# A change to a kernel

A Trainium2 kernel in Tile. Each change is traced through the code before it is run; then its result is given, and at the end why.

## The inputs

From the reference program:

~~~python
kernel_name = 'mk_adaln_ffn_d1_seqx_r4_f74301'
_drawn_inputs = setup_inputs
def setup_inputs(seed: int=0):
    np.random.seed(seed)
    _w = jnp.asarray
    def _rec_inputs():
        import jax
        import jax.numpy as jnp
        _rk = jax.random.key(seed)
        x = -1.394e-06 + 0.9999 * jax.random.normal(jax.random.fold_in(_rk, 1), (16, 256, 512), jnp.float32)
        _lenS = 256 - jax.random.randint(jax.random.fold_in(_rk, 7), (16,), 0, max(1, 256 // 4) + 1, jnp.int32)
        _lenS2 = 256 - jax.random.randint(jax.random.fold_in(_rk, 8), (16,), 0, max(1, 256 // 4) + 1, jnp.int32)
        cond_2048 = -0.00499425 + 1.0058 * jax.random.normal(jax.random.fold_in(_rk, 11), (16, 512), jnp.float32)
        return (x, cond_2048)
    x, cond_2048 = _rec_inputs()
    def _L0_cond_setup():
        import jax, jax.numpy as jnp
        import numpy as np
        B, T, D = (16, 128, 512)
        key = jax.random.key(seed)
        k0, k1, k2, k3 = jax.random.split(key, 4)
        scale = 1.0 / np.sqrt(D)
        return {'initial_state': jax.random.normal(k0, (B, D), jnp.float32), 'inputs': jax.random.normal(k1, (B, T, D), jnp.float32), 'W_ih': jax.random.normal(k2, (D, 3 * D), jnp.float32) * scale, 'W_hh': jax.random.normal(k3, (D, 3 * D), jnp.float32) * scale, 'b_ih': jnp.zeros((3 * D,), jnp.float32), 'b_hh': jnp.zeros((3 * D,), jnp.float32)}
    _L0_cond_all = _L0_cond_setup()
    _L0_cond_in = {k: v for k, v in _L0_cond_all.items() if k in ('W_ih', 'W_hh', 'b_ih', 'b_hh')}
    del _L0_cond_all
    def _L0_ffn_setup():
        import jax, jax.numpy as jnp
        import numpy as np
        IN_F, OUT_F = (512, 512)
        N_EXPERTS, RANK, TOP_K = (8, 128, 2)
        key = jax.random.key(seed)
        k_x, k_r, k_a, k_b = jax.random.split(key, 4)
        hidden_states = jax.random.normal(k_x, (4, 1024, IN_F), dtype=jnp.float32)
        router_w = jax.random.normal(k_r, (IN_F, N_EXPERTS), dtype=jnp.float32) * IN_F ** (-0.5)
        Wa = jax.random.normal(k_a, (N_EXPERTS, IN_F, RANK), dtype=jnp.float32) * IN_F ** (-0.5)
        Wb = jax.random.normal(k_b, (N_EXPERTS, RANK, OUT_F), dtype=jnp.float32) * RANK ** (-0.5)
        return {'hidden_states': hidden_states, 'router_w': router_w, 'Wa': Wa, 'Wb': Wb}
    _L0_ffn_all = _L0_ffn_setup()
    _L0_ffn_in = {k: v for k, v in _L0_ffn_all.items() if k in ('router_w', 'Wa', 'Wb')}
    del _L0_ffn_all
    return {'x': x, 'cond_2048': cond_2048, 'L0_cond_W_ih': _L0_cond_in['W_ih'], 'L0_cond_W_hh': _L0_cond_in['W_hh'], 'L0_cond_b_ih': _L0_cond_in['b_ih'], 'L0_cond_b_hh': _L0_cond_in['b_hh'], 'L0_ffn_router_w': _L0_ffn_in['router_w'], 'L0_ffn_Wa': _L0_ffn_in['Wa'], 'L0_ffn_Wb': _L0_ffn_in['Wb']}
def setup_inputs(seed=0):
    import zlib
    import numpy as np
    out = dict(_drawn_inputs(seed))
    spreads = {'L0_cond_b_ih': (0.0, 0.1), 'L0_cond_b_hh': (0.0, 0.1)}
    factors = {}
    for name, (base, spread) in spreads.items():
        noise = np.random.default_rng([zlib.crc32(name.encode()), seed]).standard_normal(out[name].shape)
        drawn = base * np.exp(spread * noise) if base else spread * noise
        out[name] = jnp.asarray(drawn.astype(out[name].dtype))
    for name, factor in factors.items():
        out[name] = (out[name] * factor).astype(out[name].dtype)
    return out
~~~

## The kernel

This version passes the check below. Lines that stand in the diff are not repeated here, as marked.

~~~python
from contextlib import ExitStack
import concourse.bass as bass
import concourse.tile as tile
from concourse import mybir
from concourse.masks import make_identity, make_upper_triangular
from concourse._compat import with_exitstack
FP = mybir.dt.float32
I32 = mybir.dt.int32
SYNC = mybir.DependencyInfo(
    mybir.DependencyClass.Sync, mybir.DependencyReason.DATA
)
AF = mybir.ActivationFunctionType
ALU = mybir.AluOpType
AX = mybir.AxisListType
PSUM = bass.MemoryType.PSUM
P = 128
TS = 8
# ... lines 18 to 23 stand in the diff
    tc: tile.TileContext,
    x: bass.AP,
    cond: bass.AP,
    w_ih: bass.AP,
    w_hh: bass.AP,
    b_ih: bass.AP,
    b_hh: bass.AP,
    router_w: bass.AP,
    wa: bass.AP,
    wb: bass.AP,
# ... lines 34 to 39 stand in the diff
    NQ = P // 32
    NB = T // TS
    NM = TS // 2
    G = 3 * D
    HE = E // 2
    const = ctx.enter_context(tc.tile_pool(name="const", bufs=1))
    xp = ctx.enter_context(tc.tile_pool(name="xp", bufs=3))
    xtp = ctx.enter_context(tc.tile_pool(name="xtp", bufs=3))
    stp = ctx.enter_context(tc.tile_pool(name="stp", bufs=3))
    rwp = ctx.enter_context(tc.tile_pool(name="rwp", bufs=2))
    chk = ctx.enter_context(tc.tile_pool(name="chk", bufs=2))
    slb = ctx.enter_context(tc.tile_pool(name="slb", bufs=3))
    dram = ctx.enter_context(
        tc.tile_pool(name="dram", bufs=2, space=bass.MemoryType.DRAM)
    )
    dramc = ctx.enter_context(
        tc.tile_pool(name="dramc", bufs=1, space=bass.MemoryType.DRAM)
    )
    moe = ctx.enter_context(tc.tile_pool(name="moe", bufs=2))
    ps_g = ctx.enter_context(tc.tile_pool(name="ps_g", bufs=1, space=PSUM))
    ps_b = ctx.enter_context(tc.tile_pool(name="ps_b", bufs=4, space=PSUM))
    ps_r = ctx.enter_context(tc.tile_pool(name="ps_r", bufs=1, space=PSUM))
    def big(name):
        return ps_b.tile([P, 512], FP, tag="big", name=name)
    xs = {}
    def load_x(i):
        xt = xp.tile([P, NM, P], FP, tag="x", name=f"x_{i}")
# ... lines 67 to 82 stand in the diff
    bhh = const.tile([P, 2, P], FP, name="bhh")
    for j in range(NJ):
# ... lines 85 to 175 stand in the diff
        gates.append(g)
# ... lines 177 to 193 stand in the diff
                lhsT=xts[m][:, q, :],
                rhs=wih[:, q, :].rearrange("p (g j d) -> p g j d", g=3, j=NJ)[
                    :, :, j, :
                ],
                start=False,
                stop=(q == NQ - 1),
                skip_group_check=True,
# ... lines 201 to 232 stand in the diff
            self.n_slabs = (2 * P * k + (P - 1) * E) // P
# ... lines 234 to 241 stand in the diff
            self.scatters, self.loads = [], []
        def ranks(self):
# ... lines 244 to 299 stand in the diff
            self.t8, self.first, self.sv = t8, first, sv
# ... lines 301 to 340 stand in the diff
                    in_offset=None,
                    bounds_check=SM * P - 1,
                    oob_is_err=False,
                ).ins
                key = f"scatter_{self.c}"
                if self.scatters:
                    tc.declare_no_dep(ins, group=key, reason="different slots")
                tc.add_to_no_dep_group(key, ins)
                for name in x_users[self.c % 2]:
                    tc.add_manual_dep(ins, name, SYNC, reason="slots")
                self.scatters.append(ins.name)
        def tables(self):
            k = self.k
            PE = [[] for _ in range(6)] + [[("ranks",)]]
            AFTER = [[] for _ in range(7)]
            AFTER[6] = [("places",), ("fetch", 0), ("fetch", 1)]
            AFTER.append([("experts",)] + [("scatter", 0), ("scatter", 1)])
            for n in range(2, k, 2):
                AFTER[-1] += [("fetch", m) for m in (n, n + 1) if m < k]
                AFTER.append([("scatter", m) for m in (n, n + 1) if m < k])
            PE += [[] for _ in range(len(AFTER) - len(PE))]
            self.PE, self.AFTER = PE, AFTER
    class Route:
        def __init__(self, i, hist, rows, chunk, k):
            self.i, self.hist, self.rows = i, hist, rows
            self.chunk, self.k = chunk, k
        def keep(self):
            hd = dram.tile([B, TS, D], FP, tag="H", bufs=14, name=f"H_{self.i}")
# ... lines 369 to 388 stand in the diff
                )
            self.rt = rt
# ... lines 391 to 416 stand in the diff
            [("fetch",), ("soft0",)],
            [],
            [("norm",)],
            [("soft1",)],
            [("soft2",)],
        ]
    class Slab:
        def __init__(self, chunk, n):
            self.chunk, self.n = chunk, n
            self.name = f"{chunk.c}_{n}"
        def load(self):
# ... lines 428 to 434 stand in the diff
                    ),
                ).ins
                for name in ch.scatters:
                    tc.add_manual_dep(ins, name, SYNC, reason="slots")
# ... lines 439 to 451 stand in the diff
                    in_offset=bass.IndirectOffsetOnAxis(
                        ap=ch.wrow[:, n : n + 1], axis=0
                    ),
                    bounds_check=E * P - 1,
                    oob_is_err=False,
# ... lines 457 to 463 stand in the diff
        def down(self):
            ps = big(f"at_ps_{self.name}")
# ... lines 466 to 484 stand in the diff
            self.ps = ps
# ... lines 486 to 506 stand in the diff
                    in_offset=bass.IndirectOffsetOnAxis(
                        ap=ix[:, self.k : self.k + 1], axis=0
                    ),
                    bounds_check=ch.n_slabs * P - 1,
                    oob_is_err=False,
                )
                self.y.append(y)
        def add(self, n):
# ... lines 515 to 528 stand in the diff
            self.ps = {}
        def prep(self):
# ... lines 531 to 555 stand in the diff
            self.rt = rt
# ... lines 557 to 565 stand in the diff
        def soft3(self):
            i = self.i
            mask = moe.tile([P, E], FP, tag="mask", name=f"mask_b{i}")
            self.cb = moe.tile([P, E], FP, tag="cb", name=f"cb_b{i}")
            top2(i, self.ex, self.sm, mask, self.cb)
            self.a = moe.tile([P, E, R], FP, tag="a", bufs=1, name=f"a_{i}")
            self.aT = moe.tile([P, E, P], FP, tag="aT", bufs=1, name=f"aT_{i}")
        def down(self, s, q):
            if q == 0:
# ... lines 575 to 581 stand in the diff
                        "p e r -> p (e r)"
                    ),
                    start=(q == 0),
                    stop=(q == NQ - 1),
# ... lines 586 to 592 stand in the diff
            )
# ... lines 594 to 605 stand in the diff
        def up(self, e):
            if e == 0:
# ... lines 608 to 614 stand in the diff
                    start=(e == 0),
                    stop=(e == E - 1),
                )
# ... lines 618 to 625 stand in the diff
            [("down", 0, 0), ("down", 0, 1)],
            [("down", 0, 2), ("down", 0, 3)],
            [("down", 1, 0), ("down", 1, 1)],
            [("down", 1, 2), ("down", 1, 3), ("trans", 0)],
            [("trans", 1), ("up", 0), ("up", 1)],
            [("up", 2), ("up", 3)],
            [("up", 4), ("up", 5)],
            [("up", 6), ("up", 7)],
        ]
        AFTER = [
            [("prep",)],
            [("soft1",)],
            [("soft2",)],
            [("soft3",)],
            [("scale", 0)],
            [("evict", 0), ("scale", 1)],
            [("evict", 1)],
            [],
            [],
            [("store",)],
        ]
    def h_in(hist, t):
        return hist[:, t, :, 0:32] if t % 2 == 0 else hist[:, t, :, 16:48]
    def step(i, t, hT, hrow, rows):
# ... lines 650 to 656 stand in the diff
                    lhsT=hT[:, q, :],
                    rhs=whh[:, q, :].rearrange("p (g j d) -> p g j d", g=3, j=NJ)[
                        :, :, j, :
                    ],
                    start=False,
                    stop=(q == NQ - 1),
# ... lines 663 to 705 stand in the diff
    starts = {}
    end = 0
    ends = []
    for k in CHUNKS:
        end += k * TS
        ends.append(end)
    ready = [e + LAG for e in ends]
    until = ready[1:] + [ready[-1] + TS * CHUNKS[-1]]
    slabs = [(2 * P * k + (P - 1) * E) // P for k in CHUNKS]
    def at_step(n, make):
        starts.setdefault(n, []).append(make)
    chunks = []
    for c, k in enumerate(CHUNKS):
        at_step(ends[c] - k * TS, lambda c=c, k=k: chunks.append(Chunk(c, k)))
        for n in range(slabs[c]):
            at_step(
                ready[c] + n * (until[c] - ready[c]) // slabs[c],
                lambda c=c, n=n: agents.append(Slab(chunks[c], n)),
# ... lines 724 to 730 stand in the diff
            )
    def advance(phase):
        for g in agents:
            if phase == 0:
                g.age = getattr(g, "age", -1) + 1
            for what, *args in (g.PE, g.AFTER)[phase][g.age]:
# ... lines 737 to 748 stand in the diff
            now += 1
            m = i * NM + t // 2
            hT = step(i, t, hT, hrow, rows)
            if m + 1 < T // 2:
                for q in (0, 1) if t % 2 == 0 else (2, 3):
                    gate_in(m + 1, q)
            advance(0)
            hrow = back(hT, f"h_{i}_{t}")
            advance(1)
            if t % 2 == 0:
# ... lines 759 to 764 stand in the diff
            agents.append(Route(i, hists[i % 3], rows, ch, k))
            if k == ch.k - 1:
                ch.tables()
                agents.append(ch)
        else:
            agents.append(Moe(i, hists[i % 3]))
    while agents or starts:
        for make in starts.pop(now, []):
            make()
        now += 1
        advance(0)
        advance(1)
_INS = [
    "x",
    "cond_2048",
    "L0_cond_W_ih",
    "L0_cond_W_hh",
    "L0_cond_b_ih",
    "L0_cond_b_hh",
    "L0_ffn_router_w",
    "L0_ffn_Wa",
    "L0_ffn_Wb",
]
_OUTS = [((16, 256, 512), "float32")]
def kernel(**inputs):
    import numpy as _np
    import concourse.bacc as _bacc
    import concourse.tile as _tile
    from concourse import mybir as _mybir
    from concourse.bass_utils import run_bass_kernel_spmd as _run
    nc = _bacc.Bacc("TRN2", target_bir_lowering=False, num_devices=1)
    arrays, args = {}, []
    for name in _INS:
        a = _np.ascontiguousarray(inputs[name])
        arrays[f"in_{name}_dram"] = a
        args.append(
            nc.dram_tensor(
                f"in_{name}_dram", a.shape, _mybir.dt.from_np(a.dtype), kind="ExternalInput"
            ).ap()
        )
    for i, (shape, dtype) in enumerate(_OUTS):
        dt = _mybir.dt.from_np(_np.dtype(dtype))
        args.append(nc.dram_tensor(f"out_{i}_dram", shape, dt, kind="ExternalOutput").ap())
    with _tile.TileContext(nc) as tc:
        gru_moe_kernel(tc, *args)
    r = _run(nc, [arrays], core_ids=[0])
    got = tuple(r.results[0][f"out_{i}_dram"] for i in range(len(_OUTS)))
    return got[0]
~~~

## The check

Each version is built for the chip and then run in the instruction-level simulator with its race detector on. The run must end, and the outputs must be finite and agree with the reference within bounds. A version can fail by a data race, a semaphore race, a deadlock, NaN or inf, wrong values, a read of memory that it has not written, or a refusal by the build. The simulator fills memory that was never written with NaN and refuses most reads of bytes that still belong to an earlier tile. Tile gives a tile its slot at its first write; tiles of one tag take their slots in the order in which the code first writes them, while other ready work may be reordered; a deadlock over slots is found when the kernel is built.

## Change 1, to the kernel above

~~~diff
--- before.py
+++ after.py
@@ -18,6 +18,14 @@
 NG = 3
 CHUNKS = [6, 9, 7, 4, 2]
 LAG = 11
+class Pinned:
+    def __init__(self, tc, engine):
+        self.tc, self.engine = tc, engine
+    def __getattr__(self, op):
+        call = getattr(self.engine, op)
+        def pinned(*args, **kwargs):
+            return self.tc.keep_in_program_order(call(*args, **kwargs))
+        return pinned
 @with_exitstack
 def gru_moe_kernel(
     ctx: ExitStack,
@@ -34,6 +42,8 @@
     out: bass.AP,
 ):
     nc = tc.nc
+    pe, dve, act = (Pinned(tc, e) for e in (nc.tensor, nc.vector, nc.scalar))
+    pool, sp = (Pinned(tc, e) for e in (nc.gpsimd, nc.sync))
     B, T, D = x.shape
     E, _, R = wa.shape
     NJ = D // P
@@ -67,16 +77,16 @@
         for j in range(NJ):
             for s in range(2):
                 p0 = 32 * j + 16 * s
-                nc.sync.dma_start(
+                sp.dma_start(
                     xt[p0 : p0 + B],
                     x[:, i * TS + s : (i + 1) * TS : 2, j * P : (j + 1) * P],
                 )
         xs[i] = xt
     load_x(0)
     h0 = const.tile([P, P], FP, name="h0")
-    nc.vector.memset(h0, 0.0)
+    dve.memset(h0, 0.0)
     for j in range(NJ):
-        nc.scalar.dma_start(
+        act.dma_start(
             h0[32 * j + 16 : 32 * j + 32, :], cond[:, j * P : (j + 1) * P]
         )
     bias = const.tile([P, 4, P], FP, name="bias")
@@ -85,91 +95,90 @@
         q32 = slice(32 * j, 32 * j + 32)
         bi = b_ih.rearrange("(g j d) -> j g d", g=3, j=NJ)[j]
         bh = b_hh.rearrange("(g j d) -> j g d", g=3, j=NJ)[j]
-        nc.scalar.dma_start(bias[q32, 1:4, :], bi[None].broadcast_to([32, 3, P]))
-        nc.scalar.dma_start(bhh[q32], bh[None, 0:2].broadcast_to([32, 2, P]))
-        nc.scalar.dma_start(bias[q32, 0:1, :], bh[None, 2:3].broadcast_to([32, 1, P]))
-    nc.vector.tensor_add(bias[:, 1:3, :], bias[:, 1:3, :], bhh)
+        act.dma_start(bias[q32, 1:4, :], bi[None].broadcast_to([32, 3, P]))
+        act.dma_start(bhh[q32], bh[None, 0:2].broadcast_to([32, 2, P]))
+        act.dma_start(bias[q32, 0:1, :], bh[None, 2:3].broadcast_to([32, 1, P]))
     wih = const.tile([P, NQ, G], FP, name="wih")
     for j in range(NJ):
-        nc.sync.dma_start(
+        sp.dma_start(
             wih[32 * j : 32 * j + 32, :, :],
             w_ih[j * P : (j + 1) * P, :].rearrange("(q c) n -> c q n", c=32),
         )
     whh = const.tile([P, NQ, G], FP, name="whh")
     for j in range(NJ):
         src = w_hh[j * P : (j + 1) * P, :].rearrange("(q c) n -> c q n", c=32)
-        nc.sync.dma_start(whh[32 * j : 32 * j + 32, :, D:G], src[:, :, 0 : 2 * D])
-        nc.sync.dma_start(whh[32 * j : 32 * j + 32, :, 0:D], src[:, :, 2 * D : G])
+        sp.dma_start(whh[32 * j : 32 * j + 32, :, D:G], src[:, :, 0 : 2 * D])
+        sp.dma_start(whh[32 * j : 32 * j + 32, :, 0:D], src[:, :, 2 * D : G])
     load_x(1)
     wr_sb = const.tile([P, NQ, E], FP, name="wr_sb")
     wa_sb = const.tile([P, NQ, E, R], FP, name="wa_sb")
     for j in range(NJ):
-        nc.sync.dma_start(
+        sp.dma_start(
             wr_sb[32 * j : 32 * j + 32, :, :],
             router_w[j * P : (j + 1) * P, :].rearrange("(q c) e -> c q e", c=32),
         )
         for q in range(NQ):
             d0 = j * P + q * 32
-            nc.sync.dma_start(
+            sp.dma_start(
                 wa_sb[32 * j : 32 * j + 32, q, :, :],
                 wa[:, d0 : d0 + 32, :].rearrange("e c r -> c e r"),
             )
     wb_sb = const.tile([P, E, D], FP, name="wb_sb")
-    nc.sync.dma_start(wb_sb, wb.rearrange("e r f -> r e f"))
+    sp.dma_start(wb_sb, wb.rearrange("e r f -> r e f"))
     wa_rows = dramc.tile([E * P, NQ * R], FP, name="wa_rows")
     for e in range(E):
-        nc.sync.dma_start(
+        sp.dma_start(
             wa_rows[e * P : (e + 1) * P, :].rearrange("p (q r) -> p q r", q=NQ),
             wa_sb[:, :, e, :],
         )
     wb_rows = wb.rearrange("e r f -> (e r) f")
     zero = const.tile([P, 512], FP, name="zero")
-    nc.gpsimd.memset(zero, 0.0)
+    pool.memset(zero, 0.0)
     ones = const.tile([P, 1], FP, name="ones")
-    nc.gpsimd.memset(ones, 1.0)
+    pool.memset(ones, 1.0)
     half = const.tile([P, 1], FP, name="half")
-    nc.gpsimd.memset(half, 0.5)
+    pool.memset(half, 0.5)
     ident = const.tile([P, P], FP, name="ident")
     make_identity(nc, ident)
     upper = const.tile([P, P], FP, name="upper")
     make_upper_triangular(nc, upper, val=1.0, diag=False)
     ones_sq = const.tile([P, P], FP, name="ones_sq")
-    nc.gpsimd.memset(ones_sq, 1.0)
+    pool.memset(ones_sq, 1.0)
     KM = max(CHUNKS)
     SM = max((2 * P * k + (P - 1) * E) // P for k in CHUNKS)
     pages = const.tile([P, KM], FP, name="pages")
     for k in range(KM):
-        nc.gpsimd.memset(pages[:, k : k + 1], float(P * k))
+        pool.memset(pages[:, k : k + 1], float(P * k))
     count = const.tile([P, SM], FP, name="count")
     for k in range(SM):
-        nc.gpsimd.memset(count[:, k : k + 1], float(k))
+        pool.memset(count[:, k : k + 1], float(k))
     before = const.tile([P, E, E], FP, name="before")
-    nc.gpsimd.memset(before, 0.0)
+    pool.memset(before, 0.0)
     for e in range(1, E):
-        nc.gpsimd.memset(before[:, e, 0:e], 1.0)
+        pool.memset(before[:, e, 0:e], 1.0)
     x_slots, x_users = [], []
     for n in range(2):
         xd = dramc.tile([SM * P, D], FP, name=f"x_slots_{n}")
-        fill = nc.sync.dma_start(
+        fill = sp.dma_start(
             xd.rearrange("(p k) f -> p k f", p=P),
             zero[:, None, :].broadcast_to([P, SM, D]),
         ).ins
         x_slots.append(xd)
         x_users.append([fill.name])
     pidx_i = const.tile([P, 1], I32, name="pidx_i")
-    nc.gpsimd.iota(pidx_i, pattern=[[0, 1]], base=0, channel_multiplier=1)
+    pool.iota(pidx_i, pattern=[[0, 1]], base=0, channel_multiplier=1)
     pidx = const.tile([P, 1], FP, name="pidx")
-    nc.gpsimd.tensor_copy(pidx, pidx_i)
+    pool.tensor_copy(pidx, pidx_i)
     hists = []
     for n in range(3):
         hist = const.tile([P, TS, NQ, 48], FP, name=f"hist_{n}")
-        nc.gpsimd.memset(hist, 0.0)
+        pool.memset(hist, 0.0)
         hists.append(hist)
     gates = []
     for n in range(NG):
         g = ps_g.tile([P, 512], FP, name=f"g_{n}")
         for j in range(NJ):
-            nc.tensor.matmul(
+            pe.matmul(
                 g[32 * j : 32 * j + 32, :], lhsT=zero[:, 0:32], rhs=zero,
                 start=True, stop=True,
             )
@@ -177,17 +186,17 @@
     xts = {}
     def seed(m):
         if m < T // 2:
-            nc.scalar.copy(gates[m % NG], bias.rearrange("p g d -> p (g d)"))
+            act.copy(gates[m % NG], bias.rearrange("p g d -> p (g d)"))
     def trans_x(m):
         if m < T // 2:
             xt = xtp.tile([P, NQ, 32], FP, tag="xT", name=f"xT_{m}")
-            nc.vector.transpose(
+            dve.transpose(
                 xt.rearrange("p q c -> p (q c)"), xs[m // NM][:, m % NM, :]
             )
             xts[m] = xt
     def gate_in(m, q):
         for j in range(NJ):
-            nc.tensor.matmul(
+            pe.matmul(
                 gates[m % NG][32 * j : 32 * j + 32, P:512].rearrange(
                     "p (g d) -> p g d", g=3
                 ),
@@ -201,32 +210,32 @@
             )
     def softmax(i, lg, nrm):
         rn = moe.tile([P, 1], FP, tag="rn", name=f"rn_{i}")
-        nc.vector.tensor_scalar_max(rn, nrm, 1e-12)
-        nc.vector.reciprocal(rn, rn)
+        dve.tensor_scalar_max(rn, nrm, 1e-12)
+        dve.reciprocal(rn, rn)
         ls = moe.tile([P, E], FP, tag="ls", name=f"ls_{i}")
-        nc.vector.tensor_scalar_mul(ls, lg[:, 0:E], rn)
+        dve.tensor_scalar_mul(ls, lg[:, 0:E], rn)
         mx = moe.tile([P, 1], FP, tag="mx", name=f"mx_{i}")
-        nc.vector.reduce_max(mx, ls, axis=AX.X)
-        nc.vector.tensor_scalar_mul(mx, mx, -1.0)
+        dve.reduce_max(mx, ls, axis=AX.X)
+        dve.tensor_scalar_mul(mx, mx, -1.0)
         ex = moe.tile([P, E], FP, tag="ex", name=f"ex_{i}")
         sm = moe.tile([P, 1], FP, tag="sm", name=f"sm_{i}")
-        nc.scalar.activation(ex, ls, AF.Exp, bias=mx, accum_out=sm)
+        act.activation(ex, ls, AF.Exp, bias=mx, accum_out=sm)
         return ex, sm
     def top2(i, ex, sm, mask, cb):
         pr = moe.tile([P, 14], FP, tag="pr", name=f"pr_{i}")
-        nc.gpsimd.memset(pr[:, E:14], 2.0)
+        pool.memset(pr[:, E:14], 2.0)
         rs = moe.tile([P, 1], FP, tag="rs", name=f"rs_{i}")
-        nc.vector.reciprocal(rs, sm)
-        nc.vector.tensor_scalar_mul(pr[:, 0:E], ex, rs)
+        dve.reciprocal(rs, sm)
+        dve.tensor_scalar_mul(pr[:, 0:E], ex, rs)
         m8 = moe.tile([P, 8], FP, tag="m8", name=f"m8_{i}")
-        nc.vector.max(m8, pr)
+        dve.max(m8, pr)
         rp = moe.tile([P, 14], FP, tag="rp", name=f"rp_{i}")
-        nc.vector.match_replace(rp, m8, pr, -1.0)
+        dve.match_replace(rp, m8, pr, -1.0)
         s2 = moe.tile([P, 1], FP, tag="s2", name=f"s2_{i}")
-        nc.vector.tensor_add(s2, m8[:, 6:7], m8[:, 7:8])
-        nc.vector.reciprocal(s2, s2)
-        nc.vector.tensor_scalar(mask, rp[:, 0:E], 0.0, None, ALU.is_lt)
-        nc.vector.scalar_tensor_tensor(cb, pr[:, 0:E], s2, mask, ALU.mult, ALU.mult)
+        dve.tensor_add(s2, m8[:, 6:7], m8[:, 7:8])
+        dve.reciprocal(s2, s2)
+        dve.tensor_scalar(mask, rp[:, 0:E], 0.0, None, ALU.is_lt)
+        dve.scalar_tensor_tensor(cb, pr[:, 0:E], s2, mask, ALU.mult, ALU.mult)
     class Chunk:
         def __init__(self, c, k):
             self.c, self.k = c, k
@@ -234,8 +243,8 @@
             self.mask = chk.tile([P, KM + 1, E], FP, tag="mask", name=f"mask_{c}")
             self.pre = chk.tile([P, KM + 1, E], FP, tag="pre", name=f"pre_{c}")
             self.cb = chk.tile([P, KM, E], FP, tag="cb", name=f"cb_{c}")
-            nc.gpsimd.memset(self.pre[:, 0, :], 0.0)
-            nc.gpsimd.memset(self.mask[:, k, :], 0.0)
+            pool.memset(self.pre[:, 0, :], 0.0)
+            pool.memset(self.mask[:, k, :], 0.0)
             self.x = x_slots[c % 2]
             self.y = dramc.tile([self.n_slabs * P, D], FP, name=f"y_slots_{c}")
             self.rows = []
@@ -244,56 +253,56 @@
             c, k = self.c, self.k
             ps = ps_r.tile([P, 512], FP, tag="rt", name=f"rank_{c}")
             n = k * E
-            nc.tensor.matmul(
+            pe.matmul(
                 ps[:, 0 : n + E], lhsT=ones_sq,
                 rhs=self.pre[:, 0 : k + 1, :].rearrange("p k e -> p (k e)"),
                 start=True, stop=False,
             )
-            nc.tensor.matmul(
+            pe.matmul(
                 ps[:, 0 : n + E], lhsT=upper,
                 rhs=self.mask[:, 0 : k + 1, :].rearrange("p k e -> p (k e)"),
                 start=False, stop=True,
             )
             self.rank = chk.tile([P, KM + 1, E], FP, tag="rank", name=f"rk_{c}")
-            nc.vector.tensor_copy(
+            dve.tensor_copy(
                 self.rank[:, 0 : k + 1, :].rearrange("p k e -> p (k e)"),
                 ps[:, 0 : n + E],
             )
         def places(self):
             c, k, S = self.c, self.k, self.n_slabs
             full = chk.tile([P, E, KM], FP, tag="full", name=f"full_{c}")
-            nc.vector.tensor_tensor(
+            dve.tensor_tensor(
                 full[:, :, 0:k],
                 self.rank[:, k, :, None].broadcast_to([P, E, k]),
                 pages[:, None, 0:k].broadcast_to([P, E, k]),
                 ALU.is_gt,
             )
             t8 = chk.tile([P, E], FP, tag="t8", name=f"t8_{c}")
-            nc.vector.reduce_sum(t8, full[:, :, 0:k], axis=AX.X)
+            dve.reduce_sum(t8, full[:, :, 0:k], axis=AX.X)
             tri = chk.tile([P, E, E], FP, tag="tri", name=f"tri_{c}")
-            nc.vector.tensor_tensor(
+            dve.tensor_tensor(
                 tri, before, t8[:, None, :].broadcast_to([P, E, E]), ALU.mult
             )
             first = chk.tile([P, E], FP, tag="first", name=f"first_{c}")
-            nc.vector.reduce_sum(first, tri, axis=AX.X)
+            dve.reduce_sum(first, tri, axis=AX.X)
             slot = chk.tile([P, KM, E], FP, tag="slot", name=f"slot_{c}")
             sv = slot[:, 0:k, :]
-            nc.vector.scalar_tensor_tensor(
+            dve.scalar_tensor_tensor(
                 sv, first[:, None, :].broadcast_to([P, k, E]), float(P),
                 self.rank[:, 0:k, :], ALU.mult, ALU.add,
             )
-            nc.vector.scalar_tensor_tensor(
+            dve.scalar_tensor_tensor(
                 sv, sv, 1.0, self.mask[:, 0:k, :], ALU.add, ALU.mult
             )
             self.hi = chk.tile([P, KM], FP, tag="hi", name=f"hi_{c}")
-            nc.vector.reduce_max(self.hi[:, 0:k], sv, axis=AX.X)
+            dve.reduce_max(self.hi[:, 0:k], sv, axis=AX.X)
             lo = chk.tile([P, KM], FP, tag="lo", name=f"lo_{c}")
-            nc.vector.reduce_sum(lo[:, 0:k], sv, axis=AX.X)
-            nc.vector.tensor_sub(lo[:, 0:k], lo[:, 0:k], self.hi[:, 0:k])
+            dve.reduce_sum(lo[:, 0:k], sv, axis=AX.X)
+            dve.tensor_sub(lo[:, 0:k], lo[:, 0:k], self.hi[:, 0:k])
             self.idx = []
             for v, what in ((self.hi, "ihi"), (lo, "ilo")):
-                ix = chk.tile([P, KM], I32, tag=what, name=f"{what}_{c}")
-                nc.vector.tensor_scalar(
+                ix = chk.tile([P, KM], I32, tag=what, bufs=3, name=f"{what}_{c}")
+                dve.tensor_scalar(
                     ix[:, 0:k], v[:, 0:k], -1.0, 0.0, ALU.add, ALU.max
                 )
                 self.idx.append(ix)
@@ -301,40 +310,40 @@
         def experts(self):
             c, k, S = self.c, self.k, self.n_slabs
             end = chk.tile([P, E], FP, tag="end", name=f"end_{c}")
-            nc.vector.tensor_add(end, self.first, self.t8)
+            dve.tensor_add(end, self.first, self.t8)
             past = chk.tile([P, SM, E - 1], FP, tag="past", name=f"past_{c}")
-            nc.vector.tensor_tensor(
+            dve.tensor_tensor(
                 past[:, 0:S, :],
                 end[:, None, 0 : E - 1].broadcast_to([P, S, E - 1]),
                 count[:, 0:S, None].broadcast_to([P, S, E - 1]),
                 ALU.is_le,
             )
             ef = chk.tile([P, SM], FP, tag="ef", name=f"ef_{c}")
-            nc.vector.reduce_sum(ef[:, 0:S], past[:, 0:S, :], axis=AX.X)
+            dve.reduce_sum(ef[:, 0:S], past[:, 0:S, :], axis=AX.X)
             self.wrow = chk.tile([P, SM], I32, tag="wrow", name=f"wrow_{c}")
-            nc.vector.tensor_scalar(
+            dve.tensor_scalar(
                 self.wrow[:, 0:S], ef[:, 0:S], float(P), pidx, ALU.mult, ALU.add
             )
             eq = chk.tile([P, KM, E], FP, tag="eq", name=f"eq_{c}")
-            nc.vector.tensor_tensor(
+            dve.tensor_tensor(
                 eq[:, 0:k, :], self.sv,
                 self.hi[:, 0:k, None].broadcast_to([P, k, E]), ALU.is_equal,
             )
-            nc.vector.tensor_mul(eq[:, 0:k, :], eq[:, 0:k, :], self.cb[:, 0:k, :])
-            whi = chk.tile([P, KM], FP, tag="whi", name=f"whi_{c}")
-            nc.vector.reduce_sum(whi[:, 0:k], eq[:, 0:k, :], axis=AX.X)
-            wlo = chk.tile([P, KM], FP, tag="wlo", name=f"wlo_{c}")
-            nc.vector.reduce_sum(wlo[:, 0:k], self.cb[:, 0:k, :], axis=AX.X)
-            nc.vector.tensor_sub(wlo[:, 0:k], wlo[:, 0:k], whi[:, 0:k])
+            dve.tensor_mul(eq[:, 0:k, :], eq[:, 0:k, :], self.cb[:, 0:k, :])
+            whi = chk.tile([P, KM], FP, tag="whi", bufs=3, name=f"whi_{c}")
+            dve.reduce_sum(whi[:, 0:k], eq[:, 0:k, :], axis=AX.X)
+            wlo = chk.tile([P, KM], FP, tag="wlo", bufs=3, name=f"wlo_{c}")
+            dve.reduce_sum(wlo[:, 0:k], self.cb[:, 0:k, :], axis=AX.X)
+            dve.tensor_sub(wlo[:, 0:k], wlo[:, 0:k], whi[:, 0:k])
             self.w = [whi, wlo]
         def fetch(self, k):
             ht = moe.tile([P, D], FP, tag="ht2", bufs=2, name=f"ht2_{self.c}_{k}")
-            nc.sync.dma_start(ht, self.rows[k].rearrange("b t d -> (b t) d"))
+            sp.dma_start(ht, self.rows[k].rearrange("b t d -> (b t) d"))
             self.ht = getattr(self, "ht", {})
             self.ht[k] = ht
         def scatter(self, k):
             for ix in self.idx:
-                ins = nc.gpsimd.indirect_dma_start(
+                ins = pool.indirect_dma_start(
                     out=self.x[:, :],
                     out_offset=bass.IndirectOffsetOnAxis(ap=ix[:, k : k + 1], axis=0),
                     in_=self.ht[k][:, :],
@@ -369,20 +378,20 @@
             for j in range(NJ):
                 for s in range(2):
                     p0 = 32 * j + 16 * s
-                    nc.sync.dma_start(
+                    sp.dma_start(
                         hd[:, s:TS:2, j * P : (j + 1) * P],
                         self.rows[p0 : p0 + B, s:TS:2, :],
                     )
             self.chunk.rows.append(hd)
         def fetch(self):
             self.ht = moe.tile([P, D], FP, tag="ht", name=f"ht_{self.i}")
-            nc.sync.dma_start(
+            sp.dma_start(
                 self.ht, self.chunk.rows[self.k].rearrange("b t d -> (b t) d")
             )
         def logits(self):
             rt = ps_r.tile([P, 512], FP, tag="rt", name=f"rt_{self.i}")
             for q in range(NQ):
-                nc.tensor.matmul(
+                pe.matmul(
                     rt[:, 0:E],
                     lhsT=self.hc[:, q, :], rhs=wr_sb[:, q, :],
                     start=(q == 0), stop=(q == NQ - 1),
@@ -391,26 +400,26 @@
         def gather(self):
             self.hc = moe.tile([P, NQ, P], FP, tag="hc", name=f"hc_{self.i}")
             for q in range(NQ):
-                nc.gpsimd.tensor_copy(
+                pool.tensor_copy(
                     self.hc[:, q, :].rearrange("p (b t) -> p b t", t=TS),
                     self.hist[:, :, q, 16:32].rearrange("p t b -> p b t"),
                 )
         def soft0(self):
             self.lg = moe.tile([P, E], FP, tag="lgs", name=f"lg_{self.i}")
-            nc.vector.tensor_copy(self.lg, self.rt[:, 0:E])
+            dve.tensor_copy(self.lg, self.rt[:, 0:E])
         def norm(self):
             i = self.i
             junk = moe.tile([P, D], FP, tag="junk", bufs=1, name=f"junk_{i}")
             ss = moe.tile([P, 1], FP, tag="ss", name=f"ss_{i}")
-            nc.scalar.activation(junk, self.ht, AF.Square, accum_out=ss)
+            act.activation(junk, self.ht, AF.Square, accum_out=ss)
             self.nrm = moe.tile([P, 1], FP, tag="nrm", name=f"nrm_{i}")
-            nc.gpsimd.tensor_tensor(self.nrm, ss, half, ALU.pow)
+            pool.tensor_tensor(self.nrm, ss, half, ALU.pow)
         def soft1(self):
             self.ex, self.sm = softmax(self.i, self.lg, self.nrm)
         def soft2(self):
             ch, k = self.chunk, self.k
             top2(self.i, self.ex, self.sm, ch.mask[:, k, :], ch.cb[:, k, :])
-            nc.gpsimd.tensor_add(ch.pre[:, k + 1, :], ch.pre[:, k, :], ch.mask[:, k, :])
+            pool.tensor_add(ch.pre[:, k + 1, :], ch.pre[:, k, :], ch.mask[:, k, :])
         PE = [[], [("logits",)], [], [], [], []]
         AFTER = [
             [("keep",), ("gather",)],
@@ -428,7 +437,7 @@
             n, ch = self.n, self.chunk
             self.xg = slb.tile([P, P // 32, P], FP, tag="xg", name=f"xg_{self.name}")
             for j in range(NJ):
-                ins = nc.sync.dma_start(
+                ins = sp.dma_start(
                     self.xg[32 * j : 32 * j + 32],
                     ch.x[n * P : (n + 1) * P, j * P : (j + 1) * P].rearrange(
                         "(g s) d -> s g d", s=32
@@ -439,13 +448,15 @@
                 ch.loads.append(ins.name)
             if n == ch.n_slabs - 1:
                 x_users[ch.c % 2] = ch.loads
+        def weights(self):
+            n, ch = self.n, self.chunk
             self.wa = slb.tile([P, NQ, R], FP, tag="wag", name=f"wag_{self.name}")
             self.wb = slb.tile([P, D], FP, tag="wbg", name=f"wbg_{self.name}")
             for dst, src in (
                 (self.wa.rearrange("p q r -> p (q r)"), wa_rows[:, :]),
                 (self.wb[:, :], wb_rows),
             ):
-                nc.gpsimd.indirect_dma_start(
+                pool.indirect_dma_start(
                     out=dst,
                     out_offset=None,
                     in_=src,
@@ -457,7 +468,7 @@
                 )
         def turn(self):
             self.xt = slb.tile([P, NQ, P], FP, tag="xgT", bufs=2, name=f"xgT_{self.name}")
-            nc.vector.transpose(
+            dve.transpose(
                 self.xt.rearrange("p q (g s) -> p g q s", s=32),
                 self.xg.rearrange("p g (q c) -> p g q c", c=32),
             )
@@ -466,19 +477,19 @@
             for q in range(NQ):
                 for c in range(NJ):
                     c32 = slice(32 * c, 32 * c + 32)
-                    nc.tensor.matmul(
+                    pe.matmul(
                         ps[c32, 0:P], lhsT=self.wa[:, q, c32], rhs=self.xt[:, q, :],
                         start=(q == 0), stop=(q == NQ - 1),
                     )
             self.ps = ps
         def mid(self):
             self.at = slb.tile([P, P], FP, tag="at", bufs=2, name=f"at_{self.name}")
-            nc.scalar.copy(self.at, self.ps[:, 0:P])
+            act.copy(self.at, self.ps[:, 0:P])
         def up(self):
             ps = big(f"y_ps_{self.name}")
             for c in range(NJ):
                 c32 = slice(32 * c, 32 * c + 32)
-                nc.tensor.matmul(
+                pe.matmul(
                     ps[c32, :], lhsT=self.at[:, c32], rhs=self.wb,
                     start=True, stop=True,
                 )
@@ -486,21 +497,21 @@
         def store(self):
             n = self.n
             y = slb.tile([P, D], FP, tag="y", bufs=2, name=f"y_{self.name}")
-            nc.scalar.copy(y, self.ps)
-            nc.sync.dma_start(self.chunk.y[n * P : (n + 1) * P, :], y)
-        PE = [[], [], [], [("down",)], [("up",)]]
-        AFTER = [[("load",)], [], [("turn",)], [("mid",)], [("store",)]]
+            act.copy(y, self.ps)
+            sp.dma_start(self.chunk.y[n * P : (n + 1) * P, :], y)
+        PE = [[], [], [], [], [("down",)], [("up",)]]
+        AFTER = [[("load",)], [], [("weights",)], [("turn",)], [("mid",)], [("store",)]]
     class Combine:
         def __init__(self, i, chunk, k):
             self.i, self.chunk, self.k = i, chunk, k
         def load(self):
             i, ch = self.i, self.chunk
             self.xr = moe.tile([P, D], FP, tag="xr", name=f"xr_{i}")
-            nc.sync.dma_start(self.xr, x[:, i * TS : (i + 1) * TS, :])
+            sp.dma_start(self.xr, x[:, i * TS : (i + 1) * TS, :])
             self.y = []
             for n, ix in enumerate(ch.idx):
                 y = slb.tile([P, D], FP, tag=f"yg{n}", bufs=2, name=f"yg_{i}_{n}")
-                nc.gpsimd.indirect_dma_start(
+                pool.indirect_dma_start(
                     out=y[:, :],
                     out_offset=None,
                     in_=ch.y[:, :],
@@ -515,14 +526,14 @@
             i, k = self.i, self.k
             if n == 0:
                 self.o = moe.tile([P, D], FP, tag="o", name=f"o_{i}")
-            nc.vector.scalar_tensor_tensor(
+            dve.scalar_tensor_tensor(
                 self.o, self.y[n], self.chunk.w[n][:, k : k + 1],
                 self.o if n else self.xr, ALU.mult, ALU.add,
             )
             if n:
-                nc.sync.dma_start(out[:, i * TS : (i + 1) * TS, :], self.o)
-        PE = [[], [], [], []]
-        AFTER = [[("load",)], [], [("add", 0)], [("add", 1)]]
+                sp.dma_start(out[:, i * TS : (i + 1) * TS, :], self.o)
+        PE = [[], [], [], [], []]
+        AFTER = [[("load",)], [], [], [("add", 0)], [("add", 1)]]
     class Moe:
         def __init__(self, i, hist):
             self.i, self.hist = i, hist
@@ -531,25 +542,25 @@
             i = self.i
             hc = moe.tile([P, NQ, P], FP, tag="hc", name=f"hc_{i}")
             for q in range(NQ):
-                nc.gpsimd.tensor_copy(
+                pool.tensor_copy(
                     hc[:, q, :].rearrange("p (b t) -> p b t", t=TS),
                     self.hist[:, :, q, 16:32].rearrange("p t b -> p b t"),
                 )
             sq = moe.tile([P, NQ, P], FP, tag="sq", bufs=1, name=f"sq_{i}")
-            nc.gpsimd.tensor_mul(sq, hc, hc)
+            pool.tensor_mul(sq, hc, hc)
             self.hc, self.sq = hc, sq
             self.xr = moe.tile([P, D], FP, tag="xr", name=f"xr_{i}")
-            nc.sync.dma_start(self.xr, x[:, i * TS : (i + 1) * TS, :])
+            sp.dma_start(self.xr, x[:, i * TS : (i + 1) * TS, :])
         def route(self):
             i = self.i
             rt = ps_r.tile([P, 512], FP, tag="rt", name=f"rt_{i}")
             for q in range(NQ):
-                nc.tensor.matmul(
+                pe.matmul(
                     rt[:, 0:E], lhsT=self.hc[:, q, :], rhs=wr_sb[:, q, :],
                     start=(q == 0), stop=(q == NQ - 1),
                 )
             for q in range(NQ):
-                nc.tensor.matmul(
+                pe.matmul(
                     rt[:, E : E + 1], lhsT=self.sq[:, q, :], rhs=ones,
                     start=(q == 0), stop=(q == NQ - 1),
                 )
@@ -557,9 +568,9 @@
         def soft1(self):
             i = self.i
             lg = moe.tile([P, E + 1], FP, tag="lg", name=f"lg_{i}")
-            nc.vector.tensor_copy(lg, self.rt[:, 0 : E + 1])
+            dve.tensor_copy(lg, self.rt[:, 0 : E + 1])
             nrm = moe.tile([P, 1], FP, tag="nrm", name=f"nrm_{i}")
-            nc.gpsimd.tensor_tensor(nrm, lg[:, E : E + 1], half, ALU.pow)
+            pool.tensor_tensor(nrm, lg[:, E : E + 1], half, ALU.pow)
             self.lg, self.nrm = lg, nrm
         def soft2(self):
             self.ex, self.sm = softmax(self.i, self.lg, self.nrm)
@@ -575,7 +586,7 @@
                 self.ps["a", s] = big(f"a_ps_{self.i}_{s}")
             for c in range(NJ):
                 c32 = slice(32 * c, 32 * c + 32)
-                nc.tensor.matmul(
+                pe.matmul(
                     self.ps["a", s][c32, :],
                     lhsT=self.hc[:, q, c32],
                     rhs=wa_sb[:, q, s * HE : (s + 1) * HE, :].rearrange(
@@ -586,7 +597,7 @@
                 )
         def scale(self, s):
             e4 = slice(s * HE, (s + 1) * HE)
-            nc.vector.tensor_mul(
+            dve.tensor_mul(
                 self.a[:, e4, :],
                 self.ps.pop(("a", s)).rearrange("p (e r) -> p e r", e=HE),
                 self.cb[:, e4, None].broadcast_to([P, HE, R]),
@@ -594,12 +605,12 @@
         def trans(self, s):
             ps = big(f"aT_ps_{self.i}_{s}")
             for k in range(HE):
-                nc.tensor.transpose(
+                pe.transpose(
                     ps[:, k * P : (k + 1) * P], self.a[:, s * HE + k, :], ident
                 )
             self.ps["t", s] = ps
         def evict(self, s):
-            nc.scalar.copy(
+            act.copy(
                 self.aT[:, s * HE : (s + 1) * HE, :].rearrange("p e t -> p (e t)"),
                 self.ps.pop(("t", s)),
             )
@@ -608,7 +619,7 @@
                 self.ps["o"] = big(f"o_ps_{self.i}")
             for c in range(NJ):
                 c32 = slice(32 * c, 32 * c + 32)
-                nc.tensor.matmul(
+                pe.matmul(
                     self.ps["o"][c32, :],
                     lhsT=self.aT[:, e, c32],
                     rhs=wb_sb[:, e, :],
@@ -618,8 +629,8 @@
         def store(self):
             i = self.i
             o = moe.tile([P, D], FP, tag="o", name=f"o_{i}")
-            nc.vector.tensor_add(o, self.ps.pop("o"), self.xr)
-            nc.sync.dma_start(out[:, i * TS : (i + 1) * TS, :], o)
+            dve.tensor_add(o, self.ps.pop("o"), self.xr)
+            sp.dma_start(out[:, i * TS : (i + 1) * TS, :], o)
         PE = [
             [],
             [("route",)],
@@ -650,7 +661,7 @@
         g = gates[(i * NM + t // 2) % NG]
         for q in range(NQ):
             for j in range(NJ):
-                nc.tensor.matmul(
+                pe.matmul(
                     g[32 * j : 32 * j + 32, 0 : 3 * P].rearrange(
                         "p (g d) -> p g d", g=3
                     ),
@@ -663,43 +674,44 @@
                     skip_group_check=True,
                 )
         rz = stp.tile([P, 2 * P], FP, tag="rz", name=f"rz_{i}_{t}")
-        nc.scalar.activation(rz, g[:, P : 3 * P], AF.Tanh, scale=0.5)
+        act.activation(rz, g[:, P : 3 * P], AF.Tanh, scale=0.5)
         n = stp.tile([P, P], FP, tag="n", name=f"n_{i}_{t}")
-        nc.vector.scalar_tensor_tensor(
+        dve.scalar_tensor_tensor(
             n, rz[:, 0:P], 1.0, g[:, 0:P], ALU.add, ALU.mult
         )
-        nc.vector.scalar_tensor_tensor(
+        dve.scalar_tensor_tensor(
             n, n, 0.5, g[:, 3 * P : 4 * P], ALU.mult, ALU.add
         )
-        nc.scalar.activation(n, n, AF.Tanh)
+        act.activation(n, n, AF.Tanh)
         zh = stp.tile([P, P], FP, tag="zh", name=f"zh_{i}_{t}")
-        nc.vector.scalar_tensor_tensor(
+        dve.scalar_tensor_tensor(
             zh, rz[:, P : 2 * P], 1.0, hrow, ALU.add, ALU.mult
         )
         zc = stp.tile([P, P], FP, tag="zc", name=f"zc_{i}_{t}")
-        nc.vector.tensor_scalar(zc, rz[:, P : 2 * P], -0.5, 0.5, ALU.mult, ALU.add)
-        nc.vector.tensor_mul(n, n, zc)
+        dve.tensor_scalar(zc, rz[:, P : 2 * P], -0.5, 0.5, ALU.mult, ALU.add)
+        dve.tensor_mul(n, n, zc)
         hn = rows[:, t, :]
-        nc.vector.scalar_tensor_tensor(hn, zh, 0.5, n, ALU.mult, ALU.add)
+        dve.scalar_tensor_tensor(hn, zh, 0.5, n, ALU.mult, ALU.add)
         hist = hists[i % 3]
         lo = 16 if t % 2 == 0 else 0
-        nc.vector.transpose(
+        dve.transpose(
             hist[:, t, :, lo : lo + 32], hn.rearrange("p (q c) -> p q c", q=NQ)
         )
         return h_in(hist, t)
     def back(hT, name):
         hrow = stp.tile([P, P], FP, tag="h", name=name)
-        nc.vector.transpose(hrow.rearrange("p (q c) -> p q c", q=NQ), hT)
+        dve.transpose(hrow.rearrange("p (q c) -> p q c", q=NQ), hT)
         return hrow
     h0T = const.tile([P, NQ, 48], FP, name="h0T")
-    nc.gpsimd.memset(h0T, 0.0)
-    nc.vector.transpose(h0T[:, :, 0:32], h0.rearrange("p (q c) -> p q c", q=NQ))
+    pool.memset(h0T, 0.0)
+    dve.transpose(h0T[:, :, 0:32], h0.rearrange("p (q c) -> p q c", q=NQ))
     hT = h0T[:, :, 16:48]
     hrow = back(hT, "h_first")
+    trans_x(0)
+    trans_x(1)
+    dve.tensor_add(bias[:, 1:3, :], bias[:, 1:3, :], bhh)
     seed(0)
     seed(1)
-    trans_x(0)
-    trans_x(1)
     for q in range(NQ):
         gate_in(0, q)
     agents = []
@@ -724,7 +736,7 @@
             )
         for n in range(k):
             at_step(
-                until[c] + len(Slab.PE) + n,
+                until[c] + len(Slab.PE) + 2 * n,
                 lambda c=c, k=k, n=n: agents.append(
                     Combine(ends[c] // TS - k + n, chunks[c], n)
                 ),
@@ -737,12 +749,17 @@
                 getattr(g, what)(*args)
         if phase == 1:
             agents[:] = [g for g in agents if g.age + 1 < len(g.PE)]
+    def new_rows(i):
+        rows = rwp.tile([P, TS, P], FP, tag="rows", name=f"rows_{i}")
+        dve.memset(rows[0:1, 0, 0:1], 0.0)
+        return rows
     n_sparse = sum(CHUNKS)
     now = 0
+    rows_next = new_rows(0)
     for i in range(NB):
         if i + 2 < NB:
             load_x(i + 2)
-        rows = rwp.tile([P, TS, P], FP, tag="rows", name=f"rows_{i}")
+        rows, rows_next = rows_next, None
         for t in range(TS):
             for make in starts.pop(now, []):
                 make()
@@ -759,6 +776,8 @@
                 trans_x(m + 2)
             else:
                 seed(m + 2)
+            if t == TS - 2:
+                rows_next = new_rows(i + 1)
         if i < n_sparse:
             ch = chunks[-1]
             k = i - (ends[ch.c] // TS - ch.k)
~~~

### Trace

**Step 1. Hunks in order.**
- `Pinned` wraps each engine; every call on a wrapped engine goes through `tc.keep_in_program_order`.
- Startup: engine names change; `tensor_add(bias…)` moves to after `trans_x(0)` and `trans_x(1)`, before the seeds.
- Tags `ihi`, `ilo`, `whi`, `wlo` get `bufs=3` instead of 2.
- `Slab`: the two weight gathers move from `load` to `weights` at age 2; turn goes to 3, down/mid to 4, up/store to 5.
- `Combine`: `add` moves to ages 3 and 4; starts are spaced `2 * n`, after `len(Slab.PE)` = 6.
- `rows`: tile `i + 1` gets a one-element memset at `t == TS - 2` of block i.

**Step 2. What pinning makes dangerous.** Each engine now issues its instructions as written, those of `make_identity` and `make_upper_triangular` apart. If the first write of a tile waits for a slot whose last reader is written later, the engine stalls there. It is a deadlock only if that reader is itself queued behind the stall or needs something that is. The body of `keep_in_program_order` is not shown. `sp.dma_start(...).ins` needs it to hand back the instruction; that cannot be settled from the printed lines. The order is taken as per engine.

**Step 3. Time table.** NB = 32, TS = 8. `ends` = 48, 120, 176, 208, 224; `ready` = 59, 131, 187, 219, 235; `until` = 131, 187, 219, 235, 251. Slabs = 19, 25, 21, 15, 11. Combine loads: chunk 0 at 137..147, chunk 1 at 193..209, chunk 2 at 225..237, chunk 3 at 241..247, chunk 4 at 257 and 259. Moe 28 to 31 start at 232, 240, 248, 256.

**Step 4. Does `rows` wait on a later reader?** `rows_0` is touched at the start and `rows_1` at step 6. `rows_2` is touched at step 14 and takes `rows_0`'s slot; Route 0's `keep` was written at step 8. `rows_32`, at step 254, replaces `rows_30`, which only VectorE reads. The memset covers one element, but `hn = rows[:, t, :]` writes every t before `keep` reads it. No unwritten byte is read.

**Step 5. Startup order.** `seed(0)` reads `bias` after the moved `tensor_add`. The transposes need only `xs[0]`, since m = 0 and 1 lie in block 0. The fill of `x_slots` waits for the `zero` memset, which waits for no SyncE work. That closes.

**Step 6. Chunk tags.** `ihi` of chunk 3 (step 214) replaces chunk 0's, last read at 147. Chunk 4's (230) replaces chunk 1's, last read at 209. With two slots chunk 4 would have waited for chunk 2's read at 237, so `bufs=3` carries weight. `whi` of chunk 4 (231) follows chunk 1's last add at 213. `wrow` keeps two slots: chunk 3 writes at 215, chunk 1's last `weights` is at 184 + 2 = 186; chunk 4 writes at 231, chunk 2's last is at 217 + 2 = 219. `mask`, `pre` and `cb` of chunk 4, first written at 208, follow chunk 2's `experts` at 183.

**Step 7. Slab tags at the tightest spacing.** Chunk 3 starts 15 slabs in 16 steps, so spacing is one. `xg` has three slots: slab n turns at s+3 and slab n+3 loads at s+3. Both are in phase 1 and n is earlier in `agents`, so the turn is written first. `wbg`: `up` of n is in phase 0 of s+5, `weights` of n+3 in phase 1 of s+5. Both close by one phase or one list position. `xgT`, `at` and `y` have room to spare.

**Step 8. PSUM slots, tag `big`, 4.** In one step slabs hold at most one `at_ps` and one `y_ps`. A Moe holds two at worst: a0 and a1, then a1 and t0, then t1 and o. The sum is exactly 4, and `mid`, `store`, `scale` and `evict` free them in the following phase 1. The single `rt` bank is copied out in the step that fills it. Gates rotate by 3: `seed(m+2)` overwrites pair m-1's bank after its reads.

**Step 9. Combine's own tags.** `yg1` has two slots: combine n+2 loads at s+4 and n's `("add", 1)` is at s+4, earlier in the list. `yg0` and `xr` are freed at s+3. Across Moe, though, `xr` is shared. Does that deadlock?

**Step 10. `xr` near the end.** Chunk 2's n=3 loads at 231 and Moe 28 at 232, after n=2's add at 232. Then n=4's SyncE load at 233 finds Moe 28 holding one slot until 241 and n=3 holding the other until its add at 234. This is a wait on a later instruction, so the stall is real.

Does n=3's add at 234 need anything on SyncE behind the stall? Its `xr` and gathers date from 231. Its `o` slot comes from n=1's output DMA at 231. VectorE work up to 234 includes turns of slabs loaded at 231 or earlier and `trans_x` of block 29, loaded at 216. n=2's output at 233 precedes n=4's load in the list. Nothing needed lies behind the stall; it lifts at 234.

**Step 11. The rest of the same pattern.** n=5 (235) waits for the add at 236, n=6 (237) for 238. Their `o` slots come from output DMAs written at 233 and 235, ahead of the stalls. The freed slot is reused from the free pool, so n=5 need not wait for Moe 28. Moe 29 (240) follows n=6's add. Chunk 3's loads at 243, 245 and 247 wait for 244, 246 and 248. Moe 30 (248) waits for Moe 29's store at 249, whose `o` uses chunk 3 n=1's slot, output at 247 before n=3's load. Chunk 4's load at 259 waits for 260. Each stall lasts about one step, while a slab's load-to-turn distance is three. No cycle closes.

**Step 12. DRAM ordering.** Chunk 1's last scatter, age 11 = step 131, precedes slab 0's load at 131 in the list, so `ch.scatters` is complete. Last slab stores are at 132, 189, 222, 238, 254; the combines start at 137, 193, 225, 241, 257. The DMA completion waits come from Tile's dependencies.

**Step 13. Space.** With 32-byte padding: const 108992, x/xT/step/rows 25088, chk 7872 including 256 new, slb 35840, moe 33984; total 211776 bytes. The Trainium skill's SBUF page leaves about 208 KiB = 212992 after the DMA scratch. It fits by about 1,200 bytes.

**Step 14. Weighing.** No operand changes legality, and the arithmetic is the same. The riskiest new access is the pinned `xr` load at step 233. It is closed by `("add", 0)` at age 3, whose inputs were all queued before it. What remains is the unseen ordering call and the free-slot choice. The forecast is a pass.

Verdict before the run: it passes the check (chance of passing: 77 in 100).

### Result

The version passed the check.

## Why change 1 passed

A near version deadlocked:

~~~text
DeadlockException: Deadlock detected!
Tile yg_18_0_15367 (needed by I-15370, InstDMACopy from kernel.py::27) is waiting for a slot of tag 'yg0' of pool 'slb' (bufs=2); all of that tag's slots are held by yg_16_0_14924, yg_17_0_15129.
Tile yg_18_1_15371 (needed by I-15374, InstDMACopy from kernel.py::27) is waiting for a slot of tag 'yg1' of pool 'slb' (bufs=2); all of that tag's slots are held by yg_16_1_14928, yg_17_1_15133.
Tile ihi_4_15225 (needed by I-15226, InstTensorScalarPtr from kernel.py::27) is waiting for a slot of tag 'ihi' of pool 'chk' (bufs=2); all of that tag's slots are held by ihi_2_11196, ihi_3_13799.
[cut]
~~~

From that version to this one:

~~~diff
--- before.py
+++ after.py
@@ -302,5 +302,5 @@
             self.idx = []
             for v, what in ((self.hi, "ihi"), (lo, "ilo")):
-                ix = chk.tile([P, KM], I32, tag=what, name=f"{what}_{c}")
+                ix = chk.tile([P, KM], I32, tag=what, bufs=3, name=f"{what}_{c}")
                 dve.tensor_scalar(
                     ix[:, 0:k], v[:, 0:k], -1.0, 0.0, ALU.add, ALU.max
@@ -331,7 +331,7 @@
             )
             dve.tensor_mul(eq[:, 0:k, :], eq[:, 0:k, :], self.cb[:, 0:k, :])
-            whi = chk.tile([P, KM], FP, tag="whi", name=f"whi_{c}")
+            whi = chk.tile([P, KM], FP, tag="whi", bufs=3, name=f"whi_{c}")
             dve.reduce_sum(whi[:, 0:k], eq[:, 0:k, :], axis=AX.X)
-            wlo = chk.tile([P, KM], FP, tag="wlo", name=f"wlo_{c}")
+            wlo = chk.tile([P, KM], FP, tag="wlo", bufs=3, name=f"wlo_{c}")
             dve.reduce_sum(wlo[:, 0:k], self.cb[:, 0:k, :], axis=AX.X)
             dve.tensor_sub(wlo[:, 0:k], wlo[:, 0:k], whi[:, 0:k])
~~~

The tightest place is chunk 4's `places`, at step 230. It writes `ihi_4` on VectorE. The third buffer in `tag=what, bufs=3` leaves it a slot of chunk 0 or 1, whose last gathers were issued at steps 147 and 209.

With two slots the holders are `ihi_2` and `ihi_3`, as the message says. Chunk 2's combines start at 225, 227, … 237, so `ihi_2` is still to be read by the gathers of n = 3 to 6. The gather of n = 3 fills `yg_18_0`, which needs a slot held by `yg_16_0` and `yg_17_0`. `yg_16_0` is freed by `("add", 0)` of n = 1, also at step 230. Chunk 4 entered `agents` at 224 and that combine at 227, so the add stands behind the stalled `ihi_4` write on the pinned VectorE. That closes the cycle.

`whi` and `wlo` need the same. `whi_4` is written at 231, while chunk 2's adds run until 241 on the same engine. Three slots leave it one of chunk 0 or 1; chunk 1's is last read at 212 (`wlo` at 213). The visible part of the message does not name these two, and a version with only one of the hunks was not run.

The deciding rule comes from the code and the message: under program order, a first write must not wait for a slot whose freeing reader depends on work queued behind it.

On a chip. No chip run of this version is shown, and a pass in the simulator leaves that open.

The trace in hindsight. The forecast was right. Step 6 decided it: with two slots chunk 4 "would have waited for chunk 2's read at 237", and the third slot removes that wait. It did not follow the wait round through `yg0` to the adds; the message supplies the `yg0` wait, and the code the adds. One detail of step 6 is false: chunk 4's constructor at 208 writes only `mask` and `pre`, while `cb` is first written by Route 26's `soft2` at step 221, so the conclusion there still holds. Step 2 left `keep_in_program_order` and its return value open; the build's success settles that `.ins` works on what it returns. Steps 2 and 11 rested on unseen builder behaviour, the ordering call and the free-slot choice. The pass settles that the `xr` stalls of steps 10 and 11 close no cycle, and that the space of step 13 fits.

To carry over. When engines are pinned to program order and consumers are spaced further apart, recount for each tag the step of the last read against the step at which a later tile takes that slot, and follow the reader's own slot waits back to the stalled engine.
